# A change to a kernel

A Trainium2 kernel in raw Bass for eight cores. Each change is traced through the code before it is run; then its result is given, and at the end why.

## The inputs

The reference program's inputs, by name, type and shape, before any split over the cores:

~~~text
L0_attn_x: float32 [4, 1024, 128]
L0_attn_ln_w: float32 [128]
L0_attn_ln_b: float32 [128]
L0_attn_W_in: float32 [128, 512]
L0_attn_conv_w: float32 [256, 1, 4]
L0_attn_conv_b: float32 [256]
L0_attn_W_xproj: float32 [256, 136]
L0_attn_W_dt: float32 [8, 256]
L0_attn_b_dt: float32 [256]
L0_attn_A_log: float32 [256, 64]
L0_attn_D: float32 [256]
L0_attn_W_out: float32 [256, 128]
L0_ffn_wqkv: float32 [2, 128, 1536]
L0_ffn_q_scale: float32 [2, 64]
L0_ffn_k_scale: float32 [2, 64]
L0_ffn_wo: float32 [2, 512, 128]
L0_ffn_ln_g: float32 [2, 128]
L0_ffn_ln_b: float32 [2, 128]
L0_ffn_w1: float32 [2, 128, 682]
L0_ffn_b1: float32 [2, 682]
L0_ffn_w2: float32 [2, 341, 128]
L0_ffn_b2: float32 [2, 128]
L0_c: float32 [4, 128]
L0_wmod: float32 [128, 768]
~~~

## The kernel

This version passes the check below. Parts that the changes do not touch are left out, as marked.

~~~python
from contextlib import ExitStack
import numpy as np
import concourse.bass as bass
from concourse import mybir
F32 = mybir.dt.float32
BF16 = mybir.dt.bfloat16
ALU = mybir.AluOpType
ACT = mybir.ActivationFunctionType
AX = mybir.AxisListType.X
P = 128
BATCHES = 4
CORES = 8
PARTS = CORES // BATCHES
L = 1024
BANK = 512
# ... lines 16 to 28 left out
PAIRS = HEADS // 2
# ... lines 30 to 48 left out
BLOCKS = 2 * PAIRS
SQUARES = 2 * PAIRS
STEPS = NC2 * BLOCKS
# ... lines 52 to 79 left out
class Steps:
# ... lines 81 to 86 left out
    def wait(self, k=None):
        self.eng.wait_ge(self.sem, self.k if k is None else k)
# ... lines 89 to 98 left out
LATE_INV_AT = {1: range(0, 4)}
# ... lines 100 to 106 left out
def adaln_block(nc, x, vecs, W_in, conv_w, W_xproj, W_dt, A_log, W_out, wqkv, wo, w1, w2, wmod,
# ... lines 108 to 110 left out
    with ExitStack() as ctx:
# ... lines 112 to 115 left out
        ps = ctx.enter_context(nc.psum_tensor("ps", [P, 8, BANK], F32))
# ... lines 117 to 119 left out
        ident16 = sb("ident16", [P, P], BF16)
# ... lines 121 to 145 left out
        mask = sb("mask", [P, 2, BANK], BF16)
# ... lines 147 to 187 left out
        warm_tile = bc[:, 0:BANK // 2].bitcast(BF16)
# ... lines 189 to 233 left out
        names = """consts_in centre_in x0_in x1_in vecs_in warm_up mod_in mamba_in attn_in silu_c mod_ps mod_sb consts_ok prep_ok a_ok
            ln_dev ln_sq ln_var_ps ln_eps ln_rstd ln_bc ln_kept hres_ok gate_ok xn_ok xi_ps conv_ok xc_ps z_ps u_ok zs_ok
            wxt_ps wxt_ok wstep_ps wstep_ok bc_ps bc_ok b_out c_out dt_ps sp_abs sp_y sp_t sp_relu sp_ok du_ok up_free up_acc
            ct_ps ct_ok dbu_ok dbp_ok tail_ok da_ok h_ok hc_ok y_acc ht_ps ht_ok yt_acc y_up gated gated_t back_ps gated_up
            mix_ps x1_ok batch_ok
            ident16_ok qbd_ok w0_in w1_in w0_ok w1_ok hs_ok v_ps v_ok v_moved qk_ps sq_ok ss_ps halves_ok raw_ok
            norm_log norm_exp norm_min inv_ps qcol_ps q_ok k_ok
            sim_ps max_ok exp_ok sum_ok rsum_ok prob_ok pt_ps pt_ok o_ps o_ok wo_ps attn_ok fs_ok
            f_dev f_sq f_kept f_var f_eps f_rstd f_bc f_norm f_in rest_sum rest_ok ag_ps g_ok ff_ok w2_ps f_out
            end_ok stored
            vec_step act_step pool_step marks""".split()
        s = {n: sem(n) for n in names}
        b_in = [sem(f"b_in{k}") for k in range(ROWS_B)]
        c_in = [sem(f"c_in{k}") for k in range(C_PIECES)]
        mod_loads = [(wmod_s, wmod), (ident[:], k_ident)]
        x_in = [s["x0_in"], s["x1_in"]]
        mamba_loads = [(w_in, W_in),
                       (convw, conv_w[0:P].rearrange("d o k -> o (d k)").broadcast_to([P, P * TAPS])),
                       (conv_cols, conv_w[P:DI].rearrange("d o k -> d (o k)")),
                       (A, A_log.rearrange("(m p) n -> p m n", p=P)),
                       (w_x, W_xproj.rearrange("(m p) n -> p m n", p=P)),
                       (w_dt[0:RANK], W_dt),
                       (w_out, W_out.rearrange("(m p) n -> p m n", p=P))]
        def layer_loads(l):
            full = (FB - 1) * P
            return [(w_qkv[l], wqkv[l]), (tables[l], k_tables),
                    (w_o[l], wo[l].rearrange("(a p) n -> p a n", p=P)), (w_1[l], w1[l]),
                    (w_2[l][:, 0:FB - 1, :], w2[l, 0:full].rearrange("(a p) n -> p a n", p=P)),
                    (w_2[l][0:FROWS[-1], FB - 1, :], w2[l, full:HID])]
        N_LOADS = len(layer_loads(0))
        weights_in, weights_ok = [s["w0_in"], s["w1_in"]], [s["w0_ok"], s["w1_ok"]]
        def head_halves(w):
            return w[:, 0:2 * INNER].rearrange("p (h a d) -> p h a d", a=2, d=DH // 2)
        def table(act, name):
            act.sem_inc(s["marks"], 1)
            act.preload_act_table_set(name)
        block = ctx.enter_context(nc.Block())
        @block.sync
        def _(sp):
            for ch in range(NC2):
                sp.dma_start(xT[:, ch * BANK:(ch + 1) * BANK], x[:, ch * BANK:(ch + 1) * BANK]).then_inc(x_in[ch], 16)
            for dst, src in mod_loads:
                sp.dma_start(dst, src).then_inc(s["mod_in"], 16)
            for dst, src in mamba_loads:
                sp.dma_start(dst, src).then_inc(s["mamba_in"], 16)
            for dst, src in layer_loads(0):
                sp.dma_start(dst, src).then_inc(weights_in[0], 16)
            sp.dma_start(heads[:], k_heads).then_inc(s["consts_in"], 16)
            sp.dma_start(unhead[:], k_spread).then_inc(s["consts_in"], 16)
            def b_load(G):
                sp.dma_start(B_row[G % ROWS_B], b_rows[G:G + 1].broadcast_to([P, L])).then_inc(b_in[G % ROWS_B], 16)
            sp.wait_ge(s["bc_ok"], NC2)
            sp.dma_start(b_rows, bc[0:NS]).then_inc(s["b_out"], 16)
            sp.dma_start(c_rows, bc[NS:2 * NS, WARM:T0]).then_inc(s["c_out"], 16)
            sp.wait_ge(s["b_out"], 16)
            def c_load(k):
                states = slice(k * C_PIECE, (k + 1) * C_PIECE)
                sp.dma_start(C_up[:, states, :], c_rows[states].unsqueeze(0).broadcast_to([P, C_PIECE, UPRIGHT]))\
                    .then_inc(c_in[k], 16)
            for G in range(2):
                b_load(G)
            sp.wait_ge(s["c_out"], 16)
            c_load(0)
            for G in range(2, ROWS_B):
                b_load(G)
            for G in range(ROWS_B, NS):
                sp.wait_ge(s["dbu_ok"], G - ROWS_B + 1)
                sp.wait_ge(s["dbp_ok"], HALVES * (G - ROWS_B + 1))
                b_load(G)
                if G % C_PIECE == ROWS_B and G // C_PIECE + 1 < C_PIECES:
                    c_load(G // C_PIECE + 1)
            sp.wait_ge(s["batch_ok"], NC2)
            for dst, src in layer_loads(1):
                sp.dma_start(dst, src).then_inc(weights_in[1], 16)
            for l in range(LAYERS):
                sp.wait_ge(s["v_ok"], ATILES * (l + 1) + 2)
                sp.dma_start(vtok[0:WIN, 1:NWIN:2, :], vtok[WIN:P, 0:NWIN - 1:2, :]).then_inc(s["v_moved"], 16)
                sp.dma_start(vtok[WIN:P, 1:NWIN:2, :], vtok[0:WIN, 2:NWIN:2, :]).then_inc(s["v_moved"], 16)
            for ch, (c0, c1) in enumerate(FCOLS):
                sp.wait_ge(s["end_ok"], ch + 1)
                sp.dma_start(out[:, c0 - WIN:c1 - WIN], xT[:, A0 + c0:A0 + c1]).then_inc(s["stored"], 16)
# ... lines 315 to 320 stand in the diff
                return mm
            def on_all_rows(bank, ch, width):
                for t in range(len(blocks_of(width))):
                    n = min(P, width - t * P)
                    mm = pe.matmul(ps[:, bank, t * P:t * P + n], rstd[:, ch, t:t + 1].broadcast_to([P, P]),
                                   ident[:, P - n:], start=True, stop=True)
                return mm
            def deviations(src, waits):
                for ch in range(NC2):
                    pe.wait_ge(*waits[ch])
                    x_ch = src(ch)
                    pe.matmul(ps[:, 4 + ch, 0:x_ch.shape[1]], centre[:], x_ch, start=True, stop=True)\
                        .then_inc(s["ln_dev"], 1)
            def ln_variances(q):
                for ch in range(NC2):
                    pe.wait_ge(s["ln_sq"], NC2 * q + ch + 1)
                    variances(6 + ch, lnB, ch * BANK, LN_WIDTHS[q]).then_inc(s["ln_var_ps"], 1)
            def ln_roots(q):
                for ch in range(NC2):
                    pe.wait_ge(s["ln_rstd"], NC2 * q + ch + 1)
                    on_all_rows(6 + ch, ch, LN_WIDTHS[q]).then_inc(s["ln_bc"], 1)
            def chunk(ap, ch, width=BANK, first=0):
                return ap[:, first + ch * width:first + (ch + 1) * width]
            for name in ("pt_ps", "o_ps"):
                pe.sem_inc(s[name], 2)
            pe.wait_ge(s["warm_up"], 1)
            for k in range(WARM_UPS):
                pe.matmul(ps[:, 7, :], warm_tile[:, 0:P], warm_tile, start=True, stop=True)
            pe.wait_ge(s["centre_in"], 16)
            deviations(lambda ch: chunk(xT, ch), [(x_in[ch], 16) for ch in range(NC2)])
            ln_variances(0)
            pe.wait_ge(s["silu_c"], 1)
            pe.wait_ge(s["mod_in"], 16 * len(mod_loads))
            for j in range(6):
                mm = pe.matmul(ps[:, 0, j:j + 1], wmod_s[:, j * D:(j + 1) * D], silu_c[:], start=True, stop=True)
            mm.then_inc(s["mod_ps"], 1)
            ln_roots(0)
            deviations(lambda ch: chunk(hres, ch), [(s["hres_ok"], ch + 1) for ch in range(NC2)])
            ln_variances(1)
            ln_roots(1)
            pe.wait_ge(s["mamba_in"], 16 * len(mamba_loads))
            for m in range(HALVES):
                mm = pe.transpose(ps[0:RANK, 0, m * P:(m + 1) * P], w_x[:, m, 0:RANK], ident[:])
            mm.then_inc(s["wxt_ps"], 1)
            def step_weights():
                pe.wait_ge(s["wxt_ok"], 1)
                for m in range(HALVES):
                    mm = pe.matmul(ps[:, 1, m * DI:(m + 1) * DI], w_xT[:, m * P:(m + 1) * P], w_dt[0:RANK, :],
                                   start=True, stop=True, skip_group_check=True)
                mm.then_inc(s["wstep_ps"], 1)
            pe.wait_ge(s["prep_ok"], 1)
            for ch in range(NC2):
                pe.wait_ge(s["xn_ok"], ch + 1)
                pe.matmul(ps[:, 2 + ch, :], w_in[:, P:DI], chunk(xn, ch, first=TAPS - 1), start=True, stop=True)\
                    .then_inc(s["xi_ps"], 1)
                if ch == 0:
                    step_weights()
            pe.wait_ge(s["wstep_ok"], 1)
            for ch in range(NC2):
                for k in range(TAPS):
                    mm = pe.matmul(ps[:, ch, :], w_taps[:, k, :], chunk(xn, ch, first=k),
                                   start=(k == 0), stop=(k == TAPS - 1))
                mm.then_inc(s["xc_ps"], 1)
            pe.wait_ge(s["conv_ok"], 1)
            def raw_steps(m, ch):
                for k in (1, 0):
                    mm = pe.matmul(ps[:, 2 - 2 * m + ch, :], w_step[:, k, m * P:(m + 1) * P], chunk(u[:, k, :], ch),
                                   start=(k == 1), stop=(k == 0), skip_group_check=True)
                return mm
            pe.wait_ge(s["u_ok"], 2)
            raw_steps(0, 0).then_inc(s["dt_ps"], 1)
            pe.wait_ge(s["u_ok"], 3)
            raw_steps(0, 1).then_inc(s["dt_ps"], 1)
            raw_steps(1, 0)
            raw_steps(1, 1).then_inc(s["dt_ps"], 1)
            def bc_rows(ch):
                for m in range(HALVES):
                    mm = pe.matmul(ps[:, 4 + ch, :], w_x[:, m, RANK:], chunk(u[:, m, :], ch),
                                   start=(m == 0), stop=(m == HALVES - 1))
                mm.then_inc(s["bc_ps"], 1)
            pe.wait_ge(s["ln_kept"], NC2 * 2)
            for ch in range(NC2):
                bc_rows(ch)
            pe.wait_ge(s["ln_bc"], NC2 * 2)
            pe.wait_ge(s["xn_ok"], NC2)
            for b in range(T_BLOCKS):
                block_of = slice(TAPS - 1 + T0 + b * P, TAPS - 1 + T0 + (b + 1) * P)
                mm = pe.matmul(ps[:, 6 + b // 2, b % 2 * DI:(b % 2 + 1) * DI], xn[:, block_of], w_in[:, DI:],
                               start=(b % 2 == 0), stop=True, skip_group_check=True)
            mm.then_inc(s["z_ps"], 1)
            pe.wait_ge(s["bc_ok"], NC2)
            for m in range(HALVES):
                mm = pe.matmul(ps[:, 4, m * UPRIGHT:(m + 1) * UPRIGHT], w_in[:, DI + m * P:DI + (m + 1) * P],
                               xn[:, TAPS - 1 + WARM:TAPS - 1 + T0], start=(m == 0), stop=True, skip_group_check=True)
            mm.then_inc(s["z_ps"], 1)
            for b in range(T_BLOCKS):
                for m in range(HALVES):
                    mm = pe.matmul(ps[:, 5, b * NS:(b + 1) * NS], u[:, m, T0 + b * P:T0 + (b + 1) * P],
                                   w_x[:, m, RANK + NS:], start=(b == 0 and m == 0), stop=(m == HALVES - 1),
                                   skip_group_check=True)
            mm.then_inc(s["ct_ps"], 1)
            pe.wait_ge(s["up_free"], 1)
            for m in range(HALVES):
                mm = pe.matmul(ps[:, UP_BANK, m * UPRIGHT:(m + 1) * UPRIGHT], diagD[:, m, :], u[:, m, WARM:T0],
                               start=(m == 0), stop=False, skip_group_check=True)
            mm.then_inc(s["up_acc"], 1)
            pe.wait_ge(s["up_free"], HALVES)
            for b in range(T_BLOCKS):
                for m in range(HALVES):
                    mm = pe.matmul(ps[:, b // 2, b % 2 * DI + m * P:b % 2 * DI + (m + 1) * P],
                                   u[:, m, T0 + b * P:T0 + (b + 1) * P], diagD[:, m, :],
                                   start=(b % 2 == 0 and m == 0), stop=False, skip_group_check=True)
            mm.then_inc(s["y_acc"], 1)
            def turn_pair(G, k):
                bank = ps[:, HT_BANK if G < NS - 1 or k == 0 else 6, :]
                pe.wait_ge(s["h_ok"], HALVES * (G + 1))
                if G or k:
                    if G < NS - 1 or k == 0:
                        pe.wait_ge(s["ht_ok"], T_PAIRS * G + k)
                for b in range(2):
                    for m in range(HALVES):
                        tokens = slice(UPRIGHT + (2 * k + b) * P, UPRIGHT + (2 * k + b + 1) * P)
                        mm = pe.transpose(bank[:, b * DI + m * P:b * DI + (m + 1) * P], hst[G % STATES][:, m, tokens],
                                          ident[:])
                mm.then_inc(s["ht_ps"], 1)
            def sum_pair(G, k):
                pe.wait_ge(s["ht_ok"], T_PAIRS * G + k + 1)
                pe.matmul(ps[:, k, :], ident[:], turned_C[(T_PAIRS * G + k) % TURNS], start=False, stop=False,
                          skip_group_check=True).then_inc(s["yt_acc"], 1)
            def sum_upright(G):
                pe.wait_ge(s["hc_ok"], G + 1)
                pe.wait_ge(s["dbu_ok"], min(G + 5, NS))
                pe.matmul(ps[:, UP_BANK, 0:HALVES * UPRIGHT], ident[:], up_C[G % 2].rearrange("p a n -> p (a n)"),
                          start=False, stop=False, skip_group_check=True).then_inc(s["y_up"], 1)
            for G in range(NS):
                turn_pair(G, 0)
                if G:
                    sum_pair(G - 1, 1)
                    sum_upright(G - 1)
                turn_pair(G, 1)
                sum_pair(G, 0)
            sum_upright(NS - 1)
            sum_pair(NS - 1, 1)
            pe.wait_ge(s["h_ok"], HALVES * NS)
            for k in range(T_PAIRS):
                pe.wait_ge(s["gated_t"], k + 1)
                for b in range(2):
                    for m in range(HALVES):
                        mm = pe.transpose(ps[:, 7 - 4 * k, m * DI + b * P:m * DI + (b + 1) * P],
                                          gated_t[:, 2 * k + b, m * P:(m + 1) * P], ident[:])
                mm.then_inc(s["back_ps"], 1)
            for ch in range(NC2):
                pe.wait_ge(s["gated"], ch + 1)
                if ch == 0:
                    pe.wait_ge(s["gated_up"], 1)
                for m in range(HALVES):
                    mm = pe.matmul(ps[:, 4 + ch, 0:LW], w_out[:, m, :], chunk(zs[:, m, :], ch, LW),
                                   start=(m == 0), stop=(m == HALVES - 1))
                mm.then_inc(s["mix_ps"], 1)
            deviations(lambda ch: chunk(xT, ch, CW, A0), [(s["x1_ok"], ch + 1) for ch in range(NC2)])
            ln_variances(2)
            ln_roots(2)
            def project(l, st):
                ch, j = st // BLOCKS, st % BLOCKS
                c0, c1 = CCOLS[ch]
                col = (j // PAIRS) * INNER + (j % PAIRS) * P
                if j == 0:
                    pe.wait_ge(s["hs_ok"], NC2 * l + ch + 1)
                if j == 1 and l:
                    pe.wait_ge(s["f_out"], NC2 * (l - 1) + ch + 2)
                pe.wait_ge(s["halves_ok"], STEPS * l + st + 1)
                bank = 2 * (st % 2)
                pe.matmul(ps[:, bank, 0:c1 - c0], w_qkv[l][:, col:col + P], hs[:, c0:c1], start=True, stop=True)
                pe.matmul(ps[:, bank + 1, 0:c1 - c0], w_rot[l][:, col:col + P], hs[:, c0:c1],
                          start=True, stop=True).then_inc(s["qk_ps"], 1)
            def values(l, t):
                n = ATILES * l + t
                pe.wait_ge(s["v_ok"], n + 1)
                pe.matmul(ps[:, 6 + n % 2, :], hs[:, t * P:(t + 1) * P], w_qkv[l][:, 2 * INNER:],
                          start=True, stop=True).then_inc(s["v_ps"], 1)
            def norms(l, st):
                ch, kind = st // BLOCKS, st % BLOCKS // PAIRS
                first = st - st % PAIRS
                pe.wait_ge(s["sq_ok"], STEPS * l + first + PAIRS + 2)
                width = CCOLS[ch][1] - CCOLS[ch][0]
                for hp in range(PAIRS):
                    mm = pe.matmul(ps[hp * GRP:(hp + 1) * GRP, 4 + ch, 0:width], heads[:, kind, :],
                                   qsq[:, (first + hp) % SQUARES, 0:width], start=(kind == 0), stop=(kind == 1),
                                   skip_group_check=True)
                mm.then_inc(s["ss_ps"], 1)
            def query_norms(l, ch):
                pe.wait_ge(s["norm_min"], NC2 * l + ch + 1)
                c0 = CCOLS[ch][0]
                for w in range(max(ch * CWIN, 1), (ch + 1) * CWIN):
                    cols = slice(w * WIN - c0, (w + 1) * WIN - c0)
                    for h in range(2):
                        mm = pe.matmul(ps[h * DH:(h + 1) * DH, 4 + ch, w % CWIN * PAIRS:(w % CWIN + 1) * PAIRS],
                                       ninv[:, cols], ident[:, h:P:GRP],
                                       start=True, stop=True)
                mm.then_inc(s["qcol_ps"], 1)
            def inverse(l, f):
                ch, hp = f // PAIRS, f % PAIRS
                pe.wait_ge(s["norm_min"], NC2 * l + ch + 1)
                rows = slice(hp * GRP, (hp + 1) * GRP)
                if f > 1:
                    pe.wait_ge(s["k_ok"], NC2 * PAIRS * l + f)
                else:
                    pe.wait_ge(s["v_ok"], ATILES * (l + 1) + 2)
                width = CCOLS[ch][1] - CCOLS[ch][0]
                pe.matmul(ps[:, 6 + f % 2, 0:width], unhead[rows, :], ninv[rows, 0:width],
                          start=True, stop=True).then_inc(s["inv_ps"], 1)
            def scores(l, w):
                n = NWIN * l + w
                pe.wait_ge(s["exp_ok"], n + 1)
                if w < 2:
                    pe.wait_ge(s["halves_ok"], STEPS * l + STEPS - 2 + 3)
                if (w + 1) % CWIN in (0, 1):
                    pe.wait_ge(s["k_ok"], PAIRS * (NC2 * l + (w + 1) // CWIN + 1) + 1)
                pe.matmul(ps[:, n % 2, :], ident16[:], mask[:, min(w, 1), :], start=True, stop=False,
                          skip_group_check=True)
                for hp in range(PAIRS):
                    mm = pe.matmul(ps[:, n % 2, hp * P:(hp + 1) * P], qbd[:, hp, w + 1, :],
                                   kT[:, hp, w * WIN:(w + 2) * WIN], start=False, stop=True, skip_group_check=True)
                mm.then_inc(s["sim_ps"], 1)
            def turn(l, w):
                n = NWIN * l + w
                pe.wait_ge(s["prob_ok"], n + 3)
                pe.wait_ge(s["pt_ok"], n + 1)
                for hp in range(PAIRS):
                    mm = pe.transpose(ps[:, 2 + n % 2, hp * P:(hp + 1) * P], pr[:, n % 2, hp * P:(hp + 1) * P], ident[:])
                mm.then_inc(s["pt_ps"], 1)
            def weigh(l, w):
                n = NWIN * l + w
                pe.wait_ge(s["pt_ok"], n + 3)
                if w % 2:
                    pe.wait_ge(s["v_moved"], 32 * (l + 1))
                pe.wait_ge(s["o_ok"], n + 1)
                for hp in range(PAIRS):
                    for h in range(2):
                        head = slice(hp * P + h * DH, hp * P + (h + 1) * DH)
                        mm = pe.matmul(ps[h * DH:(h + 1) * DH, 4, hp * WIN:(hp + 1) * WIN], vtok[:, w, head],
                                       pT[:, n % 2, head], start=True, stop=True, skip_group_check=True)
                mm.then_inc(s["o_ps"], 1)
            def ffn(l, what, ch, f):
                K = NC2 * l + ch
                c0, c1 = FCOLS[ch]
                width = c1 - c0
                if what == "wo":
                    pe.wait_ge(s["o_ok"], NWIN * l + c1 // WIN)
                    if K and ch == 0:
                        pe.wait_ge(s["f_in"], K)
                    for hp in range(PAIRS):
                        mm = pe.matmul(ps[:, WO_BANKS[ch], 0:width], w_o[l][:, hp, :], oT[:, hp, c0 - WIN:c1 - WIN],
                                       start=(hp == 0), stop=(hp == PAIRS - 1))
                    mm.then_inc(s["wo_ps"], 1)
                if what == "dev":
                    pe.wait_ge(s["fs_ok"], K + 1)
                    if ch:
                        pe.wait_ge(s["f_in"], K)
                    else:
                        pe.wait_ge(s["attn_ok"], K + 1)
                    pe.matmul(ps[:, 5, 0:width], centre[:], fs[:, c0:c1], start=True, stop=True).then_inc(s["f_dev"], 1)
                if what == "var":
                    pe.wait_ge(s["f_sq"], K + 1)
                    pe.wait_ge(s["f_kept"], K + 1)
                    variances(5, fsq, 0, width).then_inc(s["f_var"], 1)
                if what == "norm":
                    pe.wait_ge(s["f_rstd"], K + 1)
                    on_all_rows(5, ch, width).then_inc(s["f_bc"], 1)
                if what == "ag":
                    rows, o = FROWS[f], f * P
                    a_bank, g_bank = row_banks(ch, f, l == LAYERS - 1)
                    pe.wait_ge(s["f_in"], K + 1)
                    if f == 0 and K:
                        if K <= NC2 * (LAYERS - 1):
                            pe.wait_ge(s["f_out"], K + 1)
                        else:
                            pe.wait_ge(s["end_ok"], K - NC2 * (LAYERS - 1))
                    apart = row_banks(ch, 1, l == LAYERS - 1) != row_banks(ch, 0, l == LAYERS - 1)
                    before = f - 1 if apart else f
                    if before > 0:
                        pe.wait_ge(s["ff_ok"], FB * K + before)
                    pe.matmul(ps[0:rows, a_bank, 0:width], w_1[l][:, o:o + rows], fin[:, c0:c1], start=True, stop=True)
                    pe.matmul(ps[0:rows, g_bank, 0:width], w_1[l][:, HID + o:HID + o + rows], fin[:, c0:c1],
                              start=True, stop=True).then_inc(s["ag_ps"], 1)
                if what == "w2":
                    for k, rows in enumerate(FROWS):
                        pe.wait_ge(s["ff_ok"], FB * K + k + 1)
                        mm = pe.matmul(ps[:, W2_BANKS[ch], 0:width], w_2[l][0:rows, k, :], abuf[0:rows, k, 0:width],
                                       start=(k == 0), stop=(k == FB - 1))
                    mm.then_inc(s["w2_ps"], 1)
            pe.wait_ge(s["attn_in"], 16)
            pe.wait_ge(s["consts_in"], 32)
            pe.wait_ge(s["ident16_ok"], 1)
            for l in range(LAYERS):
                pe.wait_ge(weights_in[l], 16 * N_LOADS)
                pe.wait_ge(weights_ok[l], N_SCALED)
                for st in range(STEPS + 1):
                    if st < STEPS:
                        project(l, st)
                    for f in INV_AT.get(st, ()):
                        inverse(l, f)
                    for t in VALUES_AT.get(st, ()):
                        values(l, t)
                    if st == STEPS:
                        scores(l, 0)
                    if st and st % PAIRS == 0:
                        norms(l, st - 1)
                    if st == QUERY_NORMS_AT:
                        query_norms(l, 0)
                    for piece in FFN_IN_PROJ.get(st, ()):
# ... lines 632 to 637 stand in the diff
                        turn(l, g - 2)
                    for piece in FFN_IN_ATTN.get(g, ()):
                        ffn(l, *piece)
                    if g >= 3:
                        weigh(l, g - 3)
# ... lines 643 to 648 stand in the diff
            for pieces in FFN_IN_PROJ.values():
                for piece in pieces:
                    ffn(LAYERS - 1, *piece)
        @block.scalar
        def _(act):
            own = Steps(act, s["act_step"])
            def ln_squares(q):
                width = LN_WIDTHS[q]
                for ch in range(NC2):
                    act.wait_ge(s["ln_dev"], NC2 * q + ch + 1)
                    act.activation(lnB[:, ch * BANK:ch * BANK + width], ps[:, 4 + ch, 0:width],
                                   ACT.Square).then_inc(s["ln_sq"], 1)
            def ln_eps(q):
                tiles = len(blocks_of(LN_WIDTHS[q]))
                for ch in range(NC2):
                    act.wait_ge(s["ln_var_ps"], NC2 * q + ch + 1)
                    act.activation(ln_var[:, ch, 0:tiles], ps[:, 6 + ch, 0:tiles], ACT.Identity, bias=epsv[:, 0:1]).then_inc(s["ln_eps"], 1)
            act.dma_start(centre[:], k_centre).then_inc(s["centre_in"], 16)
            act.dma_start(vec_s[:], vecs).then_inc(s["vecs_in"], 16)
            act.wait_ge(s["vecs_in"], 16)
            act.activation(silu_c[:], at["c"], ACT.Silu).then_inc(s["silu_c"], 1)
            act.wait_ge(s["consts_ok"], 1)
            for q in range(2):
                ln_squares(q)
                ln_eps(q)
            act.wait_ge(s["wxt_ps"], 1)
            act.copy(w_xT, ps[0:RANK, 0, 0:DI]).then_inc(s["wxt_ok"], 1)
            act.wait_ge(s["wstep_ps"], 1)
            act.copy(w_step.rearrange("p a n -> p (a n)"), ps[:, 1, 0:HALVES * DI]).then_inc(s["wstep_ok"], 1)
            for m, src, cols, ready in ((0, ps[:, 0, :], slice(0, BANK), (s["xc_ps"], 1)),
                                        (1, u[:, 1, :], slice(0, L), (s["conv_ok"], 1)),
                                        (0, ps[:, 1, :], slice(BANK, L), (s["xc_ps"], 2))):
                act.wait_ge(*ready)
                act.activation(u[:, m, cols], src, ACT.Silu, bias=at["conv_b"][:, m:m + 1]).then_inc(s["u_ok"], 1)
            table(act, EXP)
            for k, (m, cols) in enumerate(SPANS):
                y = spY[:, m, cols]
                act.wait_ge(s["dt_ps"], k + 1)
                act.activation(y, banks(2 - 2 * m)[:, cols], ACT.Abs, bias=at["b_dt"][:, m:m + 1]).then_inc(s["sp_abs"], 1)
                act.wait_ge(s["sp_abs"], k + 1)
                act.activation(y, y, ACT.Exp, scale=-1.0).then_inc(s["sp_y"], 1)
                act.wait_ge(s["sp_y"], k + 1)
                act.activation(spT[:, m, cols], y, ACT.Identity, scale=-0.25, bias=epsv[:, 4:5]).then_inc(s["sp_t"], 1)
            for m in range(HALVES):
                act.activation(banks(2 - 2 * m), banks(2 - 2 * m), ACT.Relu, bias=at["b_dt"][:, m:m + 1])\
                    .then_inc(s["sp_relu"], 1)
            act.wait_ge(s["mamba_in"], 16 * len(mamba_loads))
            own.done(act.activation(A, A, ACT.Exp))
            own.wait()
            act.mul(A, A, -1.0).then_inc(s["a_ok"], 1)
            act.wait_ge(s["sp_y"], len(SPANS))
            table(act, LOG)
            for m in range(HALVES):
                act.activation(spL[:, m, :], spY[:, m, :], ACT.Ln, bias=epsv[:, 1:2]).then_inc(s["sp_ok"], 1)
            table(act, SILU)
            act.wait_ge(s["z_ps"], 1)
            act.activation(zt.rearrange("p a n -> p (a n)"), banks(6), ACT.Silu).then_inc(s["zs_ok"], 1)
            act.wait_ge(s["z_ps"], 2)
            act.activation(zs[:, :, 0:UPRIGHT], ps[:, 4, 0:HALVES * UPRIGHT].rearrange("p (a n) -> p a n", a=HALVES),
                           ACT.Silu).then_inc(s["zs_ok"], 1)
            act.wait_ge(s["ct_ps"], 1)
            act.copy(C_cols.rearrange("p a n -> p (a n)"), ps[:, 5, 0:T_BLOCKS * NS]).then_inc(s["ct_ok"], 1)
            def decays(G, m):
                if G:
                    act.wait_ge(s["h_ok"], HALVES * (G - 1) + m + 1)
                act.activation(decay(m), steps[:, m, :], ACT.Exp, scale=A[:, m, G:G + 1]).then_inc(s["da_ok"], 1)
            def turned_outputs(G, k):
                n = T_PAIRS * G + k
                bank = ps[:, HT_BANK if G < NS - 1 or k == 0 else 6, :]
                act.wait_ge(s["ht_ps"], n + 1)
                if n >= TURNS:
                    act.wait_ge(s["yt_acc"], n - TURNS + 1)
                for b in range(2):
                    o = act.activation(turned_C[n % TURNS][:, b * DI:(b + 1) * DI], bank[:, b * DI:(b + 1) * DI], ACT.Copy,
                                       scale=C_cols[:, 2 * k + b, G:G + 1])
                o.then_inc(s["ht_ok"], 1)
            act.wait_ge(s["sp_ok"], HALVES)
            act.wait_ge(s["zs_ok"], 2)
            act.wait_ge(s["ct_ok"], 1)
            table(act, EXP)
# ... lines 729 to 746 left out
            def squares(l, st):
                n = STEPS * l + st
# ... lines 749 to 812 left out
            for l in range(LAYERS):
                for st in range(STEPS + 1):
                    if st == ACT_NORM_AT:
                        table(act, LOG_EXP)
                    if st < STEPS:
# ... lines 818 to 844 left out
        def _(dve):
# ... lines 846 to 868 left out
            dve.memset(warm_tile, 1.0).then_inc(s["warm_up"], 1)
# ... lines 870 to 907 left out
            dve.tensor_copy(ident16[:], ident[:]).then_inc(s["ident16_ok"], 1)
# ... lines 909 to 1017 left out
            dve.sem_inc(s["halves_ok"], 2)
# ... lines 1019 to 1045 left out
            def halves(l, st):
                ch, j = st // BLOCKS, st % BLOCKS
                n = STEPS * l + st
# ... lines 1049 to 1056 left out
                dve.tensor_tensor(qrot[:, st % 2, :, 0:c1 - c0], ps[:, 2 * (st % 2):2 * (st % 2) + 2, 0:c1 - c0],
                                  tables[l][:, t:t + 2, c0:c1], ALU.mult).then_inc(s["halves_ok"], 1)
# ... lines 1059 to 1073 left out
            def second_head(l, st):
# ... lines 1075 to 1078 left out
                dve.wait_ge(s["halves_ok"], STEPS * l + st + 3)
# ... lines 1080 to 1087 left out
            def scaled(l, f):
# ... lines 1089 to 1091 left out
                dve.wait_ge(s["raw_ok"], STEPS * l + ch * BLOCKS + PAIRS + hp + 3)
# ... lines 1093 to 1174 left out
            for l in range(LAYERS):
                for st in range(STEPS + 1):
                    for f in SCALED_AT.get(st, ()):
                        scaled(l, f)
                    if st < STEPS:
# ... lines 1180 to 1189 left out
                for g in range(NWIN + 3):
# ... lines 1191 to 1200 left out
                    if g == min(LATE_INV_AT):
                        query_norms(l, 1)
                    for j in LATE_INV_AT.get(g, ()):
# ... lines 1204 to 1214 left out
        def _(pool):
# ... lines 1216 to 1226 left out
            pool.dma_start(mask[:], k_mask).then_inc(s["attn_in"], 16)
# ... lines 1228 to 1272 left out
            def raw(l, st):
                ch, j = st // BLOCKS, st % BLOCKS
                hp, n = j % PAIRS, STEPS * l + st
                c0, c1 = CCOLS[ch]
                pool.wait_ge(s["halves_ok"], n + 3)
# ... lines 1278 to 1304 left out
            for l in range(LAYERS):
                for st in range(STEPS + 1):
                    if st < STEPS:
# ... lines 1308 to 1339 left out
def constants(part):
# ... lines 1341 to 1353 left out
    mask = np.stack([np.concatenate([usual if part else first] * PAIRS, 1), np.concatenate([usual] * PAIRS, 1)], 1)
    mask = np.concatenate([mask, mask], 0).astype(np.float32)
# ... lines 1356 to 1367 left out
    return {"k_ident": ident, "k_centre": centre, "k_heads": heads, "k_spread": spread, "k_mask": mask,
# ... lines 1369 to 1378 left out
    for core in range(CORES):
# ... lines 1380 to 1393 left out
    for core in range(CORES):
# ... lines 1395 to 1401 left out
~~~

## The check

Each version is built for the chip and then run in the instruction-level simulator with its race detector on. The run must end, and the outputs must be finite and agree with the reference within bounds. A version can fail by a data race, a semaphore race, a deadlock, NaN or inf, wrong values, a read of memory that it has not written, or a refusal by the build. The simulator fills memory that was never written with NaN and refuses most reads of bytes that still belong to an earlier tile.

## Change 1, to the kernel above

~~~diff
--- before.py
+++ after.py
@@ -315,6 +315,10 @@
             sp.wait_ge(s["stored"], 16 * NC2)
         @block.tensor
         def _(pe):
+            def keep_awake(n, left=None, right=None):
+                for k in range(n):
+                    pe.matmul(ps[:, 3, :], warm_tile[:, 0:P] if left is None else left,
+                              warm_tile if right is None else right, start=True, stop=True, skip_group_check=True)
             def variances(bank, squares, t0, width):
                 for t, c in enumerate(blocks_of(width)):
                     mm = pe.matmul(ps[:, bank, t:t + 1], squares[:, t0 + c:t0 + c + P], mean_col[:], start=True, stop=True)
@@ -632,6 +636,9 @@
                         if l:
                             ffn(l - 1, *piece)
                 for g in range(NWIN + 3):
+                    if g == min(LATE_INV_AT):
+                        pe.wait_ge(s["halves_ok"], STEPS * (l + 1) + 2)
+                        keep_awake(5, ident16[:], mask[:, 0, :])
                     if g + 1 < NWIN:
                         scores(l, g + 1)
                     if 2 <= g < NWIN + 2:
@@ -643,6 +650,8 @@
                     if g == min(LATE_INV_AT):
                         query_norms(l, 1)
                     for j in LATE_INV_AT.get(g, ()):
+                        if j == 2:
+                            keep_awake(3, ident16[:], mask[:, 0, :])
                         inverse(l, PAIRS + j)
                 for piece in FFN_BETWEEN[l]:
                     ffn(l, *piece)
~~~

### Trace

1. The diff, hunk by hunk.
 - Hunk 1 defines `keep_awake(n, left, right)` on the PE: n matmuls into `ps[:, 3, :]` with `start=True, stop=True`, and no increment.
 - Hunk 2, at `g == min(LATE_INV_AT)`, i.e. g = 1: a wait on `halves_ok` for `STEPS * (l + 1) + 2`, then five matmuls of `ident16` and `mask[:, 0, :]`.
 - Hunk 3, inside the late inverses at g = 1, j = 2: three more such matmuls.

2. Operands. `ident16` is [128,128] BF16 and `mask[:, 0, :]` is [128,512] BF16. The output is 512 fp32, 2048 bytes, exactly one bank. K = M = 128. Before the layer loop the PE waits `attn_in` ≥ 16 and `ident16_ok` ≥ 1, and `scores(l, 0)` issues the same pair of operands. Both are written, and both are legal.

3. The count on `halves_ok`. `dve.sem_inc(s["halves_ok"], 2)` gives 2, and each `halves` adds 1, so step n leaves n + 3. The last step of layer l is n = STEPS*(l+1) - 1, giving STEPS*(l+1) + 2. For l = 0 that is STEPS + 2, for l = 1 it is 2*STEPS + 2. The target is therefore the last `halves` of the layer, which reads `ps[:, 2*(st%2):2*(st%2)+2]`; STEPS is even, so that last read covers banks 2 and 3. The older wait in `scores` for w < 2 stops one short, at STEPS*(l+1) + 1, which frees banks 0 and 1 only. The new wait covers bank 3.

4. Could the new wait hang? The last `project` was issued at st = STEPS-1, ahead of it on the PE queue. The DVE performs `halves(l, STEPS-1)` inside its `st < STEPS` loop, before its own g loop, so it does not come behind consumers of `scores(l, 2)`. DVE lines 1180 to 1189 are left out. Printed evidence on the PE side: `norms(l, STEPS-1)` at st = STEPS already waits `sq_ok` ≥ STEPS*(l+1) + 2. If the squares go through Pool's `raw`, which waits `halves_ok` ≥ n + 3, the last `halves` is already a prerequisite there. No printed line makes `halves` depend on PE work at g ≥ 1.

5. Is another engine still reading bank 3? The candidates, one by one.
 - ACT squares: their source is left out, but the `sq_ok` wait in step 4 covers every square of the layer.
 - FFN of layer l-1 in the projection: `project` at j = 1 of ch 1 waits `f_out` ≥ NC2*(l-1) + 3. `ag` waits `f_out` ≥ K + 1 with K chunks before it, which implies a starting credit of 1, so this is the last chunk of layer l-1. Later projections then write bank 3, and their readers are the `halves` of step 3.
 - FFN of layer l: `wo` needs `o_ok`, which is raised only behind `weigh`, and `weigh` first runs at g = 3, so no layer-l piece can precede g = 1's matmuls.
 - Turns of layer l-1: `weigh` waited `pt_ok` for each window.
 - Mamba transposes into bank `7 - 4*k` = 3: the projections of layer 0 write over that bank first.

6. Is a later reader disturbed? In layer l, `turn(l, g-2)` starts at g = 2, with bank 2 + n%2. At g = 1 neither burst can come between a turn and its evacuation. The Trainium skill's TensorE page says MATMULs start and complete in program order, so a `pt_ps` increment from a later turn also follows all eight matmuls.

7. Does `start=True` spoil an open group? It clears the written bits of bank 3 alone. Scores groups are in banks 0 and 1, query norms in 4 + ch, inverses in 6 and 7; none is in bank 3. `turn` uses transposes of fresh data, which previously ran over the projections' leftover bits, so nothing there relied on an earlier clear.

8. Hunk 3's neighbours. j runs 0, 1, 2, 3; the burst falls between `inverse(l, PAIRS+1)` in bank 7 or 6 and `inverse(l, PAIRS+2)`. The inverses use 32- or 64-row operands, a different row tile from the full-array burst, but in other banks, so the row-tile rule on a shared bank does not apply. The added matmuls carry no wait, and the earlier `halves_ok` wait still covers them.

9. Semaphores. Only the DVE increments `halves_ok` in the printed lines, monotonically; the added wait consumes nothing and clears nothing.

10. Weighing. The riskiest access is the first write of bank 3 at g = 1, while the last `halves` might still read it; `pe.wait_ge(s["halves_ok"], STEPS * (l + 1) + 2)` closes it. The results are never read. The forecast is that the version passes.

Verdict before the run: it passes the check (chance of passing: 94 in 100).

### Result

The version passed the check.

## Why change 1 passed

A near version failed with a data race:

~~~text
PsumBankConflict: PSUM bank conflict (core 0): PE WRITE(ps) and the earlier DVE READ(ps) both use PSUM bank 3, partitions 0-31, and nothing orders them: the earlier instruction is DVE instruction #449 and engine PE is only synchronized with DVE instructions through #448.
Prior Instruction I-5204 : DVE TensorTensor wait:S[q_ok]>=8 out=[dt.float32@arena_set+25130:[[35700, 128], [1, 640]]] in=[dt.float32@ps_set+1024:[[4096, 128], [512, 2], [1, 320]], dt.float32@first_weights_set+5738:[[6698, 128], [640, 2], [1, 320]]] op=AluOpType.mult  update:S[halves_ok]++1
[cut]
~~~

From that version to this one:

~~~diff
--- before.py
+++ after.py
@@ -484,9 +484,5 @@
             deviations(lambda ch: chunk(xT, ch, CW, A0), [(s["x1_ok"], ch + 1) for ch in range(NC2)])
             ln_variances(2)
-            pe.wait_ge(s["attn_in"], 16)
-            pe.wait_ge(s["ident16_ok"], 1)
-            keep_awake(2, ident16[:], mask[:, 0, :])
             ln_roots(2)
-            keep_awake(5, ident16[:], mask[:, 0, :])
             def project(l, st):
                 ch, j = st // BLOCKS, st % BLOCKS
@@ -642,4 +638,5 @@
                 for g in range(NWIN + 3):
                     if g == min(LATE_INV_AT):
+                        pe.wait_ge(s["halves_ok"], STEPS * (l + 1) + 2)
                         keep_awake(5, ident16[:], mask[:, 0, :])
                     if g + 1 < NWIN:
~~~

The place that could most easily break is PSUM bank 3 at g = 1. `keep_awake` writes all of `ps[:, 3, :]`, while the last `halves` of the layer reads `ps[:, 2 * (st % 2):2 * (st % 2) + 2, 0:c1 - c0]`, which for an odd `st` is banks 2 and 3.

`dve.sem_inc(s["halves_ok"], 2)` plus one increment per step brings the count to STEPS * (l + 1) + 2 after that last read. The added `pe.wait_ge(s["halves_ok"], STEPS * (l + 1) + 2)` asks for exactly that. The wait already in `scores`, `STEPS * l + STEPS - 2 + 3`, asks for one less, so it frees banks 0 and 1 only.

The near version had the same five matmuls at g = 1 without the wait. It also had two bursts around `ln_roots(2)`, which this version drops; they stand before every `project` in the PE's program, so they cannot write after a `halves` read. Its message names a PE write to bank 3 and DVE instruction #449, a TensorTensor multiply that updates `halves_ok`, with PE synchronized only through #448. The input offset 1024 is two banks of 512, so the read spans banks 2 and 3. The PE instruction is cut from the message, but the kernel without bursts passes, so the writer is an added burst, and only those at g = 1 come after a `halves`. The rule comes from the message and the Trainium skill's PSUM page: two engines on one bank and quadrant must be ordered.

On a chip. No chip run of this version is shown, and a pass in the simulator leaves that open.

The trace in hindsight. The forecast was right. Step 3 decided it: the target equals the last `halves`, one above the older wait, and the near version's message confirms the gap that the added line closes.

Step 8's "32- or 64-row operands" is loose, not false. `inverse` takes `rows = slice(hp * GRP, (hp + 1) * GRP)`, so the operand has GRP rows. `ident[:, h:P:GRP]` in `query_norms` fills PAIRS columns, and `ps[hp * GRP:(hp + 1) * GRP, ...]` places PAIRS groups; GRP is not printed, but four late inverses of the second chunk need PAIRS of at least 4, and PAIRS blocks of 128 columns in one 512-column bank allow at most 4, so GRP is 32. The bank argument there stands without it.

Step 4's suggestion that the `sq_ok` wait in `norms` might already imply the last `halves` is ruled out: the near version kept that wait ahead of the g = 1 burst and still raced. Steps 4 and 5 rested partly on left-out DVE, ACT and Pool lines; the pass settles that the wait does not hang and that the detector finds no other unordered access to bank 3.

To carry over. When filler matmuls are added that write a PSUM bank, find the last reader of that exact bank and check that a wait on the PE counts it; a neighbouring wait that frees the other bank pair can be one increment short.
